# A change to a kernel

A Trainium2 kernel in Tile. Each change is traced through the code before it is run; then its result is given, and at the end why.

## The inputs

From the reference program:

~~~python
kernel_name = 'mk_conv_preact_d2_conv_nchw32_5b27bc'
~~~

The reference program's inputs, by name, type and shape:

~~~text
x: float32 [8, 32, 128, 128]
L0_conv_dct_w: float32 [256, 8, 1, 1]
L0_conv_w1: float32 [256, 256, 1, 1]
L0_conv_w2: float32 [256, 1, 3, 3]
L0_conv_w3: float32 [256, 256, 1, 1]
L0_conv_w4: float32 [256, 1, 3, 3]
L0_conv_w5: float32 [256, 256, 1, 1]
L0_conv_w6: float32 [256, 1, 3, 3]
L0_conv_inv_dct_w: float32 [256, 8, 1, 1]
L0_conv_agg_w: float32 [32, 256, 1, 1]
L1_conv_kernel: float32 [5, 5]
~~~

## The kernel

This version passes the check below. Parts that the changes do not touch are left out, as marked.

~~~python
from collections import deque
from contextlib import ExitStack
import concourse.bass as bass
import concourse.tile as tile
from concourse import mybir
from concourse._compat import with_exitstack
F32 = mybir.dt.float32
BF16 = mybir.dt.bfloat16
U32 = mybir.dt.uint32
AF = mybir.ActivationFunctionType
ALU = mybir.AluOpType
ORDERED = {mybir.EngineType.PE, mybir.EngineType.DVE, mybir.EngineType.Activation}
P = 128
C, K, H, W = 32, 8, 128, 128
CK = C * K
NO = 25
R = 8
NS = H // R
TW = 12
NT = 11
QW = TW + 4
HR = 38
HX = W + 4
SR = 6
EPS = 1e-5
C_ID = 2
C_B = 132
C_G = C_B + 152
C_G2 = C_G + 128
C_M32 = C_G2 + 32
C_M16 = C_M32 + 32
C_Q = C_M16 + 16
C_BASE = C_Q + 1
C_N = C_BASE + 4
# ... lines 35 to 51 left out
):
    nc = tc.nc
    NB = x.shape[0]
    const = ctx.enter_context(tc.tile_pool(name="const", bufs=1))
    keep = ctx.enter_context(tc.tile_pool(name="keep", bufs=1))
    xnp = ctx.enter_context(tc.tile_pool(name="xn", bufs=1))
    work = ctx.enter_context(tc.tile_pool(name="work", bufs=2))
    dram = ctx.enter_context(
        tc.tile_pool(name="dram", bufs=2, space=bass.MemoryType.DRAM)
    )
    ps_x = ctx.enter_context(
        tc.tile_pool(name="ps_x", bufs=5, space=bass.MemoryType.PSUM)
    )
    ps_d = ctx.enter_context(
        tc.tile_pool(name="ps_d", bufs=1, space=bass.MemoryType.PSUM)
    )
    def load_image(b, *engines):
        xn = xnp.tile([P, HR, HX], F32, name=f"xn_{b}", tag="xn")
        for rg in range(4):
            engine = engines[rg % len(engines)]
            s = slice(C * rg, C * (rg + 1))
            lo = 32 * rg - 3
            a, z = max(lo, 0), min(lo + HR, H)
            engine.dma_start(xn[s, a - lo : z - lo, 2 : 2 + W], x[b, :, a:z, :])
            for r in range(HR):
                y = lo + r
                if y < 0 or y >= H:
                    y = min(max(y, 0), H - 1)
                    engine.dma_start(
                        xn[s, r : r + 1, 2 : 2 + W], x[b, :, y : y + 1, :]
                    )
        return xn
    first = load_image(0, nc.scalar, nc.sync)
    cst = const.tile([P, C_N], F32, name="cst")
    nc.sync.dma_start(cst, consts)
    ident = cst[:, C_ID : C_ID + P]
    lw1 = const.tile([P, 2, CK], F32, name="lw1")
    lw3 = const.tile([P, 2, CK], F32, name="lw3")
    lw5 = const.tile([P, 2, CK], F32, name="lw5")
    ldct = const.tile([P, 2, 64], F32, name="ldct")
    lagg = const.tile([P, 2, C], F32, name="lagg")
    dwd = const.tile([P, 3, 2, 4, 3, C], F32, name="dwd")
    tb = [const.tile([P, 4, 4, W], F32, name=f"t{i}") for i in range(3)]
    tv = [const.tile([P, R + 2, W + 2], F32, name=f"tv{i}") for i in range(3)]
    for t in tv:
        nc.gpsimd.memset(t, 0.0)
    dwv = const.tile([P, 3, 9], F32, name="dwv")
    for n, w in enumerate((w2, w4, w6)):
        nc.sync.dma_start(dwv[:, n], w[P:CK].rearrange("p o a b -> p (o a b)"))
    band = const.tile([P, 5, P], F32, name="band")
    kb = const.tile([P, 25], F32, name="kb")
    ones = const.tile([C, P], F32, name="ones")
    nc.gpsimd.memset(ones, 1.0)
    neg = const.tile([P, 60], F32, name="neg")
    nc.vector.memset(neg, 0.0)
    nc.vector.tensor_copy(neg[:, 28:32], cst[:, C_B + 24 : C_B + 24 + P : 32])
    nplace = const.tile([P, 1], F32, name="nplace")
    nc.vector.tensor_scalar(nplace, cst[:, C_Q : C_Q + 1], -1.0, None, op0=ALU.mult)
    inner = const.tile([P, 2], F32, name="inner")
    for i in range(2):
        nc.vector.tensor_reduce(
            inner[:, i : i + 1],
            cst[:, C_M32 + 3 * i : C_M32 + C : 4],
            axis=mybir.AxisListType.X,
            op=ALU.add,
        )
    nc.vector.tensor_scalar(inner, inner, -1.0, 1.0, op0=ALU.mult, op1=ALU.add)
    with tc.tile_pool(name="setup", bufs=1) as sp:
        dwt = sp.tile([P, 3, 4, 9], F32, name="dwt")
        for n, w in enumerate((w2, w4, w6)):
# ... lines 122 to 127 left out
            for u in range(2):
                for dy in range(3):
                    s = slice(C * (u + dy), C * (u + dy + 1))
                    nc.gpsimd.tensor_tensor(
                        dwd[s, n, u],
                        cst[s, C_M32 : C_M32 + C]
                        .unsqueeze(1)
                        .unsqueeze(1)
                        .to_broadcast([C, 4, 3, C]),
                        dwt[s, n, :, 3 * dy : 3 * dy + 3].unsqueeze(3).to_broadcast([C, 4, 3, C]),
                        ALU.mult,
                    )
    xbp = ctx.enter_context(tc.tile_pool(name="xb", bufs=2))
    accp = ctx.enter_context(tc.tile_pool(name="acc", bufs=1))
    ps_dw = ctx.enter_context(
        tc.tile_pool(name="ps_dw", bufs=1, space=bass.MemoryType.PSUM)
    )
    dsum = keep.tile([P, R + 2, W + 2], F32, name="dsum")
    nc.gpsimd.memset(dsum, 0.0)
    held = set()
    xtd, xbd, idxd, x1d, stats = {}, {}, {}, {}, {}
    queues = {"D": deque(), "A": deque(), "P": deque(), "Q": deque()}
    PAIR = 1.95
    pairs = [0]
    now = [0]
    def push(task):
        want = next(task, None)
        if want:
            which, cost, *wait = want
            queues[which].append((cost, task, now[0] + (wait[0] if wait else 0)))
    def run(which, credit=1e9):
        q, took = queues[which], 0.0
        for _ in range(len(q) if which != "D" else 1000):
            i = next(
                (
                    i
                    for i, (c, _, at) in enumerate(q)
                    if at <= now[0] and (c != PAIR or pairs[0] < 2)
                ),
                None,
            )
            if i is None or took >= credit:
                break
            cost, task, _ = q[i]
            del q[i]
            took += cost
            pairs[0] += cost == PAIR
            push(task)
        if which == "Q":
            pairs[0] = 0
        return took
    def inverse_std(dst, var, tmp):
        nc.vector.tensor_scalar(tmp, var, EPS, None, op0=ALU.add)
        yield "A", 0
        nc.scalar.activation(tmp, tmp, AF.Sqrt)
        yield "D", 0.1
        nc.vector.reciprocal(dst, tmp)
    def group_stats(mv, name):
        lhsT = cst[:, C_G : C_G + P]
        mr = work.tile([P, 2], F32, name=f"mr_{name}", tag="mr")
        tmp = work.tile([P, 2], F32, name=f"tmp_{name}", tag="stmp")
        yield "P", 0
        pm = ps_x.tile([P, 512], F32, name=f"pm_{name}", tag="x")
# ... lines 191 to 198 left out
        pv = ps_x.tile([P, 512], F32, name=f"pv_{name}", tag="x")
# ... lines 200 to 204 left out
    def weights():
        natural, kc = {}, None
        for i, (name, w) in enumerate((("w1", w1), ("w3", w3), ("w5", w5))):
            t = accp.tile([P, 2, R * W // 2], F32, name=f"nat_{name}", tag=f"acc{i + 1}0")
# ... lines 209 to 212 left out
        kc = accp.tile([P, 2, R * W // 2], F32, name="w1_kc", tag="acc31")
# ... lines 214 to 219 left out
        for name, dst in (("w1", lw1), ("w3", lw3), ("w5", lw5)):
            for g in range(2):
                yield "P", 0
                ps = ps_x.tile([P, 512], F32, name=f"ps_{name}_{g}", tag="x")
# ... lines 224 to 230 left out
    def mixes():
        dq = work.tile([P, 2, K], F32, name="dq", tag="dq", bufs=1)
# ... lines 233 to 238 left out
        m8 = work.tile([P, 8], F32, name="m8", tag="m16", bufs=1)
        yield "D", 1.0, 10
        nc.vector.tensor_reduce(
            m8,
            cst[:, C_M32 : C_M32 + C].rearrange("p (a c) -> p c a", c=8),
            axis=mybir.AxisListType.X,
            op=ALU.add,
        )
        for m in range(2):
            nc.vector.tensor_tensor(
                ldct[:, m].rearrange("p (c i) -> p c i", i=K),
                m8.unsqueeze(2).to_broadcast([P, 8, K]),
                dq[:, m].unsqueeze(1).to_broadcast([P, 8, K]),
                ALU.mult,
            )
        iv = work.tile([P, 2, K], F32, name="iv", tag="iv", bufs=1)
        nc.sync.dma_start(iv, inv_w.rearrange("(m p) k a b -> p m (k a b)", p=P))
        ag = work.tile([C, CK], F32, name="ag", tag="xr")
        nc.sync.dma_start(ag, agg_w.rearrange("c i a b -> c (i a b)"))
        for m in range(2):
            yield "D", 0.5
            ib = work.tile([P, P], F32, name=f"ib_{m}", tag="xm")
            nc.vector.tensor_tensor(
                ib.rearrange("p (c k) -> p c k", k=K),
                cst[:, C_M16 : C_M16 + 16].unsqueeze(2).to_broadcast([P, 16, K]),
                iv[:, m].unsqueeze(1).to_broadcast([P, 16, K]),
                ALU.mult,
            )
            yield "P", 0
            ps = ps_x.tile([P, 512], F32, name=f"ps_ag_{m}", tag="x")[:, :C]
            nc.tensor.transpose(ps, ag[:, m * P : (m + 1) * P], ident[:C, :C])
            agt = work.tile([P, C], F32, name=f"agt_{m}", tag="agt")
            nc.scalar.copy(agt, ps)
            yield "P", 0
            ps2 = ps_x.tile([P, 512], F32, name=f"ps_ia_{m}", tag="x")[:, :C]
            nc.tensor.matmul(ps2, ib, agt, start=True, stop=True)
            nc.scalar.copy(lagg[:, m], ps2)
    def bands():
        nc.sync.dma_start(kb, k5.rearrange("a b -> (a b)").partition_broadcast(P))
        for dx in range(5):
            yield "D", 1.8
            nc.vector.tensor_scalar(
                band[:, dx], cst[:, 0:P], kb[:, dx : dx + 1], None, op0=ALU.mult
            )
            for i in range(1, 5):
                nc.vector.scalar_tensor_tensor(
                    band[:, dx],
                    cst[:, i : i + P],
                    kb[:, 5 * i + dx : 5 * i + dx + 1],
                    band[:, dx],
                    op0=ALU.mult,
                    op1=ALU.add,
                )
    def prep(b):
        xn = load_image(b, nc.gpsimd) if b else first
        yield "P", 0
        yield "D", 5.5
        st = work.tile([P, 8, 6], F32, name=f"st_{b}", tag="st")
        for i in range(8):
            nc.vector.bn_stats(
                st[:, i], xn[:, 3 + 4 * i : 7 + 4 * i, 2 : 2 + W]
            )
        mv = work.tile([P, 2], F32, name=f"mv_{b}", tag="mv")
        nc.vector.bn_aggr(mv, st.rearrange("p a b -> p (a b)"))
        yield "A", 0
        nc.scalar.copy(xn[:, :, 0:2], xn[:, :, 2:3].to_broadcast([P, HR, 2]))
        nc.scalar.copy(
            xn[:, :, 2 + W :], xn[:, :, 1 + W : 2 + W].to_broadcast([P, HR, 2])
        )
        mr = yield from group_stats(mv, f"a{b}")
        nc.vector.tensor_scalar(
            xn, xn, mr[:, 0:1], mr[:, 1:2], op0=ALU.subtract, op1=ALU.mult
        )
        push(sources(b, xn))
        idx = work.tile([P, 4, 8, K, 4], U32, name=f"idx_{b}", tag="idx", bufs=1)
        sq = dram.tile([NO // 2, 4, HR - 2, HX], F32, name=f"sq_{b}", tag="sq")
        for i in range((HR - 2) // SR):
            pd = ps_d.tile([P, SR // 2, HX], F32, name=f"pd_{b}_{i}", tag="pd")
            for aa in ((2, 4), (0, 0), (1, 1), (3, 2), (4, 3), (5, 5)):
                yield "D", PAIR
                push(squares(b, i, pd, xn, aa, sq, idx))
    def sources(b, xn):
        xl = dram.tile([H, W, C], F32, name=f"xl_{b}", tag="xl")
        for r in range(0, 32, 4):
            yield "P", 0
            pt = ps_x.tile([P, 4, P], F32, name=f"px_{b}_{r}", tag="x")
            for q in range(4):
                nc.tensor.transpose(pt[:, q], xn[:, 3 + r + q, 2 : 2 + W], ident)
            xs = work.tile([P, 4, P], F32, name=f"xs_{b}_{r}", tag="ct")
            nc.scalar.copy(xs, pt)
            for q in range(4):
                nc.gpsimd.dma_start(
                    xl.rearrange("(g r) x c -> r x g c", g=4)[r + q],
                    xs[:, q].rearrange("p (g c) -> p g c", c=C),
                )
        xt = xtd[b] = dram.tile([H, QW, NT, C], F32, name=f"xtd_{b}", tag="xtd")
        for j in range(QW):
            ta, tz = (1 if j < 2 else 0), (NT if j < 10 else NT - 1)
            xa = TW * ta + j - 2
            nc.gpsimd.dma_start(
                xt[:, j, ta:tz], xl[:, xa : xa + TW * (tz - ta - 1) + 1 : TW]
            )
        for ja, jz, t, at in ((0, 2, 0, 0), (10, QW, NT - 1, W - 1)):
            nc.gpsimd.dma_start(
                xt[:, ja:jz, t], xl[:, at : at + 1].to_broadcast([H, jz - ja, C])
            )
    def squares(b, i, pd, xn, aa, sq, idx):
        r0 = SR * i
        ds = []
        for e in range(2):
            o = 13 + 2 * aa[e] + e
            dy, dx = o // 5 - 2, o % 5 - 2
            ca, cz = max(0, -dx), min(HX, HX - dx)
            df = work.tile([P, SR, HX], F32, name=f"df_{b}_{i}_{o}", tag="df", bufs=4)
            nc.vector.tensor_sub(
                df[:, :, ca:cz],
                xn[:, r0 : r0 + SR, ca:cz],
                xn[:, r0 + dy : r0 + dy + SR, ca + dx : cz + dx],
            )
            ds.append((df, ca, cz))
        yield "A", 0
        for df, ca, cz in ds:
            nc.scalar.activation(df[:, :, ca:cz], df[:, :, ca:cz], AF.Square)
        yield "Q", 0
        for e in range(2):
            for h in range(2):
                df, ca, cz = ds[e]
                j = 2 * e + h
                nc.tensor.matmul(
                    pd[C * j : C * (j + 1), :, ca:cz],
                    neg[:, 28 - 4 * aa[e] : 60 - 4 * aa[e]],
                    df[:, SR // 2 * h : SR // 2 * (h + 1), ca:cz],
                    start=aa[0] == 2,
                    stop=aa[0] == 5,
                    skip_group_check=True,
                )
        if aa[0] < 5:
            return
        sm = work.tile([P, SR // 2, HX], F32, name=f"sm_{b}_{i}", tag="sm", bufs=1)
        nc.scalar.copy(sm, pd)
        for e in range(2):
            for h in range(2):
                j = 2 * e + h
                nc.gpsimd.dma_start(
                    sq[e::2, :, r0 + SR // 2 * h : r0 + SR // 2 * (h + 1)].rearrange(
                        "o g r x -> o g (r x)"
                    ),
                    sm[C * j : C * j + 24].rearrange("p r x -> p (r x)"),
                )
        q = {1: 0, 3: 1, 4: 2, 5: 3}.get(i)
        if q is not None:
            push(costs(b, q, sq, idx))
    def costs(b, i, sq, idx):
        yield "A", 0, 2
        while held:
            yield "A", 0, 1
        held.add(b)
        nc.gpsimd.dma_start(
            dsum[52:100, :, 1 : 1 + W],
# ... lines 398 to 407 left out
        v = work.tile([P, R, W + 2], F32, name=f"v_{b}_{i}", tag="v", bufs=1)
# ... lines 409 to 411 left out
        if i == 0:
            nc.vector.scalar_tensor_tensor(
                v[:, 0], dsum[:, 0], inner[:, 0:1], dsum[:, 1], op0=ALU.mult, op1=ALU.add
            )
        r1 = R - 1 if i == 3 else R
        nc.vector.tensor_add(v[:, :r1], v[:, :r1], dsum[:, 2 : 2 + r1])
        if i == 3:
            nc.vector.scalar_tensor_tensor(
                v[:, r1], dsum[:, R + 1], inner[:, 1:2], v[:, r1], op0=ALU.mult, op1=ALU.add
            )
        nc.vector.tensor_add(cost, v[:, :, 0:W], v[:, :, 1 : 1 + W])
        nc.vector.tensor_add(cost, cost, v[:, :, 2 : 2 + W])
        for h in range(0, R, 4):
            yield "P", 0
            pt = ps_x.tile([P, 4, P], F32, name=f"pt_{b}_{i}_{h}", tag="x")
            for q in range(4):
                nc.tensor.transpose(pt[:, q], cost[:, h + q], ident)
            if h:
                held.clear()
            ct = work.tile([P, 4, P], F32, name=f"ct_{b}_{i}_{h}", tag="ct")
            nc.scalar.copy(ct[:, :, 0 : 4 * NO], pt[:, :, 0 : 4 * NO])
            mx = work.tile([P, 16, K], F32, name=f"mx_{b}_{i}_{h}", tag="mx")
            for q in range(4):
                yield "D", 1.85
                y = 8 * i + h + q
                for rg in range(4):
                    c25 = ct[:, q, rg : rg + 4 * NO - 3 : 4]
                    nc.vector.max(mx[:, 4 * q + rg], c25)
                    nc.vector.max_index(
                        idx[:, rg, y // 4, :, y % 4], mx[:, 4 * q + rg], c25
                    )
        push(places(b, idx, i))
    def places(b, idx, i):
        if i == 0:
            idxd[b] = dram.tile([4, 8, K * 4, W], BF16, name=f"idxd_{b}", tag="idxd")
        yield "D", 2.6
        oc = work.tile([P, R, W + 2], F32, name=f"oc_{b}_{i}", tag="v", bufs=1)
        oc = oc.rearrange("p r w -> p (r w)")
        o, ct = oc[:, 0:256], oc[:, 256:512]
        nc.vector.tensor_copy(
            o.rearrange("p (g z) -> p g z", g=4),
            idx[:, :, 2 * i : 2 * i + 2].rearrange("p g s k y -> p g (s k y)"),
        )
        nc.vector.tensor_scalar(ct, o, 5.0, None, op0=ALU.is_ge)
        for lim in (10.0, 15.0, 20.0):
            nc.vector.scalar_tensor_tensor(ct, o, lim, ct, op0=ALU.is_ge, op1=ALU.add)
        nc.vector.scalar_tensor_tensor(o, ct, float(QW - 5), o, op0=ALU.mult, op1=ALU.add)
        o3 = o.rearrange("p (s y) -> p s y", y=4)
        nc.vector.tensor_tensor(
            o3,
            o3,
            cst[:, C_BASE : C_BASE + 4].unsqueeze(1).to_broadcast([P, 64, 4]),
            ALU.add,
        )
        yield "P", 0
        for h in range(2):
            pt = ps_x.tile([P, 512], F32, name=f"pi_{b}_{i}_{h}", tag="x")
            nc.tensor.transpose(pt[:, :P], o[:, h * P : (h + 1) * P], ident)
            li = work.tile([P, P], BF16, name=f"li_{b}_{i}_{h}", tag="li")
            nc.scalar.copy(li, pt[:, :P])
            nc.gpsimd.dma_start(
                idxd[b][2 * h : 2 * h + 2, 2 * i : 2 * i + 2].rearrange("g s k x -> g (s k) x"),
                li,
            )
        ready.add((b, i))
        if i == 3:
            ready.add(b)
    ready = set()
    xbs, xts, ibs, selss = {}, {}, {}, {}
    def gather_load(b, s4, g):
        if g == 0:
            xt = xts[b, s4] = work.tile([P, NT, C], F32, name=f"xt_{b}_{s4}", tag="xt", bufs=3)
            ys = [min(max(4 * s4 - 2 + r, 0), H - 1) for r in range(8)]
            if ys[7] - ys[0] == 7:
                nc.gpsimd.dma_start(
                    xt.rearrange("p t c -> p (t c)"),
                    xtd[b][ys[0] : ys[0] + 8].rearrange("r x t c -> (r x) (t c)"),
                )
            else:
                for r, y in enumerate(ys):
                    nc.gpsimd.dma_start(
                        xt[QW * r : QW * (r + 1)].rearrange("p t c -> p (t c)"),
                        xtd[b][y].rearrange("x t c -> x (t c)"),
                    )
        for k2 in range(2):
            ib = work.tile(
                [P, 2, 4, W], BF16, name=f"ib_{b}_{s4}_{g}_{k2}", tag="ib", bufs=5
            )
            k0 = 4 * g + 2 * k2
            nc.gpsimd.dma_start(
                ib.rearrange("p k y x -> p (k y x)"),
                idxd[b][s4 // 8, s4 % 8, 4 * k0 : 4 * k0 + 8]
                .rearrange("k x -> (k x)")
                .partition_broadcast(P),
            )
            ibs[b, s4, g, k2] = ib
    def gather_select(b, s4, g, k2=(0, 1)):
        for k2 in k2:
            sel = work.tile(
                [P, 2, 4, W], F32, name=f"sel_{b}_{s4}_{g}_{k2}", tag="sel", bufs=4
            )
            ib = ibs.pop((b, s4, g, k2))
            nc.scalar.activation(ib, ib, AF.Square, bias=nplace)
            nc.scalar.activation(sel, ib, AF.Relu, scale=-1.0, bias=1.0)
            selss[b, s4, g, k2] = sel
    def gather_pixels(b, s4, g):
        n, h = s4 // 2, s4 % 2
        if h == 0 and g == 0:
            xbs[b, n] = xbp.tile([P, 2, R, W], F32, name=f"xb_{b}_{n}", tag="xb")
        xb, xt = xbs[b, n], xts[b, s4]
        sels = [selss.pop((b, s4, g, k2)) for k2 in range(2)]
        pg = ps_x.tile([P, 4, W], F32, name=f"pg_{b}_{s4}_{g}", tag="x")
        for t in range(NT):
            xa, xz = TW * t, min(TW * (t + 1), W)
            for j in range(4):
                nc.tensor.matmul(
                    pg[C * j : C * (j + 1), :, xa:xz],
                    xt[:, t],
                    sels[j // 2][:, j % 2, :, xa:xz],
                    start=True,
                    stop=True,
                )
        nc.scalar.copy(xb[:, g, 4 * h : 4 * h + 4], pg)
        if h == 1 and g == 1:
            nc.gpsimd.dma_start(xbd[b][:, :, R * n : R * (n + 1)], xb)
    def rows_before_t(i, b, n):
        t = tb[i - 1]
        if n < NS:
            nc.sync.dma_start(t[0:64, :, 0], t[64:P, :, 3])
        else:
            nc.gpsimd.memset(t[0:64, :, 0], 0.0)
    def rows_before_v(i, b, n):
        v = tv[i - 1]
        if n < NS:
            nc.sync.dma_start(v[:, 0:2], v[:, R : R + 2])
        else:
            nc.gpsimd.memset(v[:, 0 : i + 1], 0.0)
    def pointwise_v(i, b, n, lhsT, src):
        v = tv[i - 1]
        if n == NS:
            nc.gpsimd.memset(v[:, i + 1 : 6], 0.0)
        r0, r1 = (i - 1 if n == 0 else 0), (R if n < NS else i - 1)
        for h in range(0, r1, 4):
            hr = min(4, r1 - h)
            ps = ps_x.tile([P, 4, W], F32, name=f"pv{i}_{b}_{n}_{h}", tag="x")
            for g in range(2):
                nc.tensor.matmul(
                    ps[:, :hr],
                    lhsT[:, g, P:CK],
# ... lines 561 to 564 left out
            a = max(h, r0)
            nc.scalar.copy(v[:, 2 + a : 2 + h + hr, 1 : 1 + W], ps[:, a - h : hr])
    def pointwise_t(i, b, n, lhsT, src):
        t = tb[i - 1]
        nb = 2 if n < NS else 1
        nr = 4 if n < NS else i - 1
        if n == NS and i == 1:
            nc.gpsimd.memset(t[:, :, 2], 0.0)
        else:
            for q in range(2):
                ps = ps_x.tile([P, 2, 2, W], F32, name=f"p{i}_{b}_{n}_{q}", tag="x")
                for e in range(2):
                    s = slice(C * (2 * q + e), C * (2 * q + e + 1))
                    for g in range(2):
                        rows = src(g)
                        for r in range(nr):
                            nc.tensor.matmul(
                                ps[C * r : C * (r + 1), e, :nb],
                                lhsT[:, g, s],
                                rows[:, r : r + 4 * nb - 3 : 4],
                                start=g == 0,
                                stop=g == 1,
                            )
                nc.scalar.copy(
                    t[: C * nr, 2 * q : 2 * q + 2, 2 : 2 + nb], ps[: C * nr, :, :nb]
                )
            for r in range(i - 1) if n == 0 else range(i - 1, 4) if n == NS else ():
                nc.gpsimd.memset(t[C * r : C * (r + 1), :, 2], 0.0)
        nc.sync.dma_start(t[64:P, :, 0:nb], t[0:64, :, 2 : 2 + nb])
        if nb == 2:
            nc.sync.dma_start(t[0:64, :, 1], t[64:P, :, 2])
    def depthwise_v(i, b, n):
        v = tv[i - 1]
        nr = R if n < NS else i
        out_ = accp.tile([P, R, W], F32, name=f"acc{i}_{b}_{n}_1", tag=f"acc{i}1")
        acc = out_[:, :nr]
        for k, (dy, dx) in enumerate(
            ((1, 1), (0, 0), (0, 1), (0, 2), (1, 0), (1, 2), (2, 0), (2, 1), (2, 2))
        ):
            tap = dwv[:, i - 1, 3 * dy + dx : 3 * dy + dx + 1]
            rows = v[:, dy : dy + nr, dx : dx + W]
            if k == 0:
                nc.scalar.activation(acc, rows, AF.Copy, scale=tap)
                yield out_
            else:
                nc.vector.scalar_tensor_tensor(
                    acc, rows, tap, acc, op0=ALU.mult, op1=ALU.add
                )
        yield
# ... lines 614 to 616 left out
    def depthwise_t(i, b, n):
        t = tb[i - 1].rearrange("p q (h k) w -> p q h k w", k=2)
        nb = 2 if n < NS else 1
        pt = [
            ps_dw.tile([P, 2, 2, W], F32, name=f"pw{i}_{b}_{n}_{u}", tag=f"dw{u}")
# ... lines 622 to 624 left out
        parts = ((1, 2), (0, 1)) if i != 2 and n < NS else ((0, 2),)
# ... lines 626 to 640 left out
        acc = accp.tile([P, R, W], F32, name=f"acc{i}_{b}_{n}_0", tag=f"acc{i}0")
        rows = acc.rearrange("p (k e) w -> p e k w", e=4)
# ... lines 643 to 649 left out
    def final_load(b, n):
# ... lines 651 to 654 left out
        xr = work.tile([P, 2 * W], F32, name=f"xr_{b}_{n}", tag="xr")
        xr = xr[:, : nr * nw].rearrange("p (r w) -> p r w", w=nw)
# ... lines 657 to 662 left out
        xf = xbp.tile([P, 2, R, W], F32, name=f"xf_{b}_{n}", tag="xf", bufs=1)
# ... lines 664 to 672 left out
    def final_dct(b, n, acc, xf, j0, j1):
        for r0 in range(0, R, 4):
            a, z = max(r0, j0), min(r0 + 4, j1)
            if a >= z:
                continue
            pc = [
                ps_x.tile([P, 4, W], F32, name=f"pc_{b}_{n}_{m}_{r0}", tag="x") for m in range(2)
            ]
            for h in range(2):
                for m in range(2):
                    o = 64 * ((h + m + 1) % 2)
                    nc.tensor.matmul(
                        pc[m][o : o + 64, : z - a],
                        ldct[64 * h : 64 * h + 64, m],
                        xf[64 * h : 64 * h + 64, m, a:z],
                        start=True,
                        stop=True,
                    )
            for m in range(2):
                nc.vector.tensor_mul(acc[m][:, a:z], acc[m][:, a:z], pc[m][:, : z - a])
    def final_add(b, n, acc, xr, j0, j1):
        ya = R * n - 3 + j0
        whole = j1 - j0 == R
        nr, nw = (2, W) if whole else (j1 - j0, C)
        pa = ps_x.tile([P, 512], F32, name=f"pa_{b}_{n}", tag="x")
        pa = pa[:, : nr * nw].rearrange("p (r w) -> p r w", w=nw)
        for m in range(2):
            for j in range(4):
                ra = 2 * j if whole else j0
                xa = 0 if whole else C * j
                nc.tensor.matmul(
                    pa[C * j : C * (j + 1)],
                    lagg[:, m],
                    acc[m][:, ra : ra + nr, xa : xa + nw],
                    start=m == 0,
                    stop=m == 1,
                )
        yield
        nc.vector.tensor_add(xr, xr, pa)
        nc.vector.bn_stats(stats[b][:, n], xr)
        for j in range(4):
            ra = ya + 2 * j if whole else ya
            xa = 0 if whole else C * j
            nc.gpsimd.dma_start(
                x1d[b][:, ra : ra + nr, xa : xa + nw], xr[C * j : C * (j + 1)]
            )
    def layer1(b):
        yield "D", 0.2
        mv = work.tile([P, 2], F32, name=f"mv1_{b}", tag="mv1")
        nc.vector.bn_aggr(mv, stats[b].rearrange("p a b -> p (a b)"))
        mr = yield from group_stats(mv, f"b{b}")
        dg = work.tile([C, 2, C], F32, name=f"dg_{b}", tag="dg")
# ... lines 725 to 729 left out
        pb = ps_x.tile([P, 512], F32, name=f"pb_{b}", tag="x")
# ... lines 731 to 733 left out
        bc = work.tile([P, 2, C], F32, name=f"bc_{b}", tag="bc")
        nc.scalar.copy(bc.rearrange("p a b -> p (a b)"), pb[:, : 2 * C])
        last = b == NB - 1
        if last:
            ends = xnp.tile([P, HR, HX], F32, name="ends", tag="xn")
# ... lines 739 to 741 left out
        def load(c):
            if last:
                m = work.tile([P, 2, 4, W], F32, name=f"xo_{c}", tag="sel", bufs=4)
                t = [ends[:, c // 4], ends[:, c // 4 + 1], m[:, 0], m[:, 1]]
            else:
                t = [
                    work.tile([P, 4, W], F32, name=f"{name}_{b}_{c}_{e}", tag=name)
# ... lines 749 to 758 left out
        def normalise(c):
            t = xys[c]
            for e in range(2):
                for i in range(4):
                    nc.vector.tensor_scalar(
                        t[3 - 2 * e][:, i],
                        t[e][:, i],
                        bc[:, 0, c + 4 * e + i : c + 4 * e + i + 1],
                        bc[:, 1, c + 4 * e + i : c + 4 * e + i + 1],
                        op0=ALU.subtract,
                        op1=ALU.mult,
                    )
        for c in range(0, C if last else 8, 8):
            load(c)
        push(middle(b, mr))
        for c in range(0, C, 8):
# ... lines 775 to 778 left out
            ps = [
                ps_x.tile([P, 4, W], F32, name=f"p5_{b}_{c}_{e}", tag="x") for e in range(2)
            ]
            t = xys.pop(c)
            for k, dx in enumerate((0, -2, -1, 1, 2)):
                xa, xz = max(0, -dx), min(W, W - dx)
                for h in range(2):
                    for e in range(2):
                        r, o = 64 * h, 64 * ((h + e) % 2)
                        nc.tensor.matmul(
                            ps[e][o : o + 64, :, xa:xz],
                            band[r : r + 64, dx + 2, r : r + 64],
                            t[3 - 2 * e][r : r + 64, :, xa + dx : xz + dx],
                            start=k == 0,
                            stop=k == 4,
                        )
            yield "D", 3.6 if last else 1.6
            if last and c + 8 < C:
                normalise(c + 8)
            for e in range(2):
                y = t[2 * e]
                nc.vector.tensor_add(y, y, ps[e])
                for a, z in ((0, 62), (66, P)):
# ... lines 802 to 804 left out
                    )
            if c + 8 < C and not last:
                yield "A", 0, 1
                load(c + 8)
        done.add((b, 0))
    def middle(b, mr):
        df = work.tile([P, SR, HX], F32, name=f"mid_{b}", tag="mid", bufs=1)
# ... lines 812 to 820 left out
        nc.vector.tensor_scalar(
# ... lines 822 to 825 left out
            op0=ALU.subtract,
            op1=ALU.mult,
        )
        for dy in range(5):
            if dy in (2, 4):
                yield "D", 2.0
            for dx in range(5):
                nc.vector.scalar_tensor_tensor(
# ... lines 834 to 836 left out
                    acc,
                    op0=ALU.mult,
                    op1=ALU.add,
                )
        for r in range(4):
            nc.gpsimd.dma_start(out[b, :, 62 + r], acc[C * r : C * (r + 1)])
        done.add((b, 1))
    done = set()
    steps = [(b, n) for b in range(NB) for n in range(NS + 1)]
    units = [
        (b, 2 * n + h, g) if n < NS else None
        for b, n in steps
        for h in range(2)
        for g in range(2)
    ]
    lws, funcs = (lw1, lw3, lw5), (AF.Relu, AF.Relu, AF.Sigmoid)
    accs, fins = {}, {}
    def unit(stage, u, *rest):
        if 0 <= u < len(units) and units[u]:
            if stage is gather_load:
                at = (units[u][0], units[u][1] % 8 // 2)
                until(lambda: at in ready, 4.0)
            stage(*units[u], *rest)
    def source(i, b, n):
        src = xbs.pop((b, n), None) if i == 1 else accs.pop((i - 1, b, n))
        return (lambda g: src[:, g]) if i == 1 else (lambda g: src[g])
    def end(b, n, xr, j0, j1):
        yield from final_add(b, n, accs.pop((3, b, n)), xr, j0, j1)
        if n == NS:
            push(layer1(b))
    total = 5.5 + 3.3 + 36 * 1.95 + 4 * 4.6 + 32 * 1.85 + 4 * 2.6 + 4 * 3.6 + 6.6
    owed = [0.0]
    def tick(b, i):
        now[0] += 1
        owed[0] += total / (NS - 2 if b else NS - 6) * (0.4 if i == 0 else 0.2)
        owed[0] -= run("D", owed[0]) if owed[0] > 0 else 0
        owed[0] = min(owed[0], 6.0)
    def turn(credit):
        now[0] += 1
        run("D", credit)
        run("A")
        run("P")
        run("Q")
    def until(cond, credit):
        while not cond():
            turn(credit)
    with tc.manual_schedule(engines=ORDERED):
# ... lines 884 to 886 left out
        xbd[0] = dram.tile([P, 2, H, W], F32, name="xbd_0", tag="xbd")
        for i in range(3):
            nc.gpsimd.memset(tb[i][0:64, :, 0], 0.0)
        for u in range(7):
            unit(gather_load, u)
            for _ in range({2: 3, 3: 1}.get(u, 0)):
                turn(4.0)
            unit(gather_select, u - 2)
            unit(gather_pixels, u - 3)
        u = 4
        dt = dv = kept = iter(())
        later = iter(())
        for s in range(len(steps) + 2):
            if s < len(steps):
                b, n = steps[s]
                if s == 2:
                    push(bands())
                if n == (0 if b else 4) and b + 1 < NB:
                    until(lambda: b in ready, 4.0)
                    push(prep(b + 1))
                if n == NS - 1 and b + 1 < NB:
                    until(lambda: b + 1 in ready, 4.0)
                    xbd[b + 1] = dram.tile([P, 2, H, W], F32, name=f"xbd_{b+1}", tag="xbd")
            for i in (3, 2, 1, 0):
# ... lines 911 to 913 left out
                if live:
                    bi, ni = steps[si]
                if live and i:
                    src = source(i, bi, ni)
                    pointwise_v(i, bi, ni, lws[i - 1], src)
                    new_v, new_t = depthwise_v(i, bi, ni), depthwise_t(i, bi, ni)
                    accs[i, bi, ni] = [None, next(new_v)]
                next(later, None)
                if live and not i:
                    if ni == 0:
                        x1d[bi] = dram.tile([C, H, W], F32, name=f"x1d_{bi}", tag="x1d")
                        stats[bi] = work.tile([P, NS + 1, 6], F32, name=f"stat_{bi}", tag="stat")
                    xr, xf, j0, j1 = fins.pop(si)
                run("P")
                if live and not i:
                    final_dct(bi, ni, accs[3, bi, ni], xf, j0, j1)
                run("Q")
                if s < len(steps):
                    unit(gather_select, u + 1, (0,))
                    unit(gather_load, u + 3)
                    tick(b, i)
                next(later, None)
                next(new_v, None)
                if live and i:
                    pointwise_t(i, bi, ni, lws[i - 1], src)
                next(kept, None)
                if s < len(steps):
                    unit(gather_pixels, u)
                next(dt, None)
                run("A")
                next(dv, None)
                if s < len(steps):
                    unit(gather_select, u + 1, (1,))
                    u += 1
                next(dt, None)
                kept, dv, dt = dv, new_v, new_t
                if live and not i:
                    later = end(bi, ni, xr, j0, j1)
                if not i and 0 <= s - 1 < len(steps):
                    fins[s - 1] = final_load(*steps[s - 1])
        next(kept, None)
        for _ in later:
            pass
        until(lambda: {(NB - 1, 0), (NB - 1, 1)} <= done, 4.0)
_INS = [
    "x",
# ... lines 960 to 970 left out
def _constants():
# ... lines 972 to 976 left out
    pair = (p % 32) // 2
    c[:, C_G : C_G + P] = (pair[:, None] == pair[None, :]) / 8.0
    c[:C, C_G2 : C_G2 + C] = (pair[:C, None] == pair[None, :C]) / 2.0
    c[p, C_M32 + p % 32] = 1.0
    c[p, C_M16 + p // 8] = 1.0
    c[:, C_Q] = p
    c[:, C_BASE : C_BASE + 4] = (p % TW)[:, None] + QW * np.arange(4)[None, :]
    return c
def kernel(**inputs):
    import numpy as _np
# ... lines 987 to 994 left out
    for name, a in given.items():
        a = _np.ascontiguousarray(a)
        arrays[f"in_{name}_dram"] = a
        args.append(
            nc.dram_tensor(
# ... lines 1000 to 1003 left out
    args.append(
        nc.dram_tensor("out_0_dram", shape, _mybir.dt.float32, kind="ExternalOutput").ap()
# ... lines 1006 to 1008 left out
    r = _run(nc, [arrays], core_ids=[0])
    return r.results[0]["out_0_dram"]
~~~

## The check

Each version is built for the chip and then run in the instruction-level simulator with its race detector on. The run must end, and the outputs must be finite and agree with the reference within bounds. A version can fail by a data race, a semaphore race, a deadlock, NaN or inf, wrong values, a read of memory that it has not written, or a refusal by the build. The simulator fills memory that was never written with NaN and refuses most reads of bytes that still belong to an earlier tile. Tile gives a tile its slot at its first write; tiles of one tag take their slots in the order in which the code first writes them, while other ready work may be reordered; a deadlock over slots is found when the kernel is built.

## Change 1, to the kernel above

~~~diff
--- before.py
+++ after.py
@@ -16,13 +16,15 @@
 NO = 25
 R = 8
 NS = H // R
-TW = 12
-NT = 11
+TW = 11
+NT = 12
+HW = W // 2
 QW = TW + 4
 HR = 38
 HX = W + 4
 SR = 6
 EPS = 1e-5
+NP = 3
 C_ID = 2
 C_B = 132
 C_G = C_B + 152
@@ -105,8 +107,24 @@
     neg = const.tile([P, 60], F32, name="neg")
     nc.vector.memset(neg, 0.0)
     nc.vector.tensor_copy(neg[:, 28:32], cst[:, C_B + 24 : C_B + 24 + P : 32])
+    place = cst[:, C_Q : C_Q + 1]
     nplace = const.tile([P, 1], F32, name="nplace")
-    nc.vector.tensor_scalar(nplace, cst[:, C_Q : C_Q + 1], -1.0, None, op0=ALU.mult)
+    nc.vector.tensor_scalar(nplace, place, -1.0, None, op0=ALU.mult)
+    ident_b = const.tile([P, P], BF16, name="ident_b")
+    nc.vector.tensor_copy(ident_b, ident)
+    half = const.tile([P, 1], F32, name="half")
+    base = const.tile([P, 4], F32, name="base")
+    nc.vector.tensor_scalar(half, place, float(HW), None, op0=ALU.is_ge)
+    nc.vector.scalar_tensor_tensor(
+        base,
+        half.to_broadcast([P, 4]),
+        -float(HW % TW),
+        cst[:, C_BASE : C_BASE + 4],
+        op0=ALU.mult,
+        op1=ALU.add,
+    )
+    nc.vector.tensor_scalar(half, base[:, 0:1], 0.0, float(TW), op0=ALU.is_lt, op1=ALU.mult)
+    nc.vector.tensor_scalar(base, base, half, None, op0=ALU.add)
     inner = const.tile([P, 2], F32, name="inner")
     for i in range(2):
         nc.vector.tensor_reduce(
@@ -318,30 +336,52 @@
                 yield "D", PAIR
                 push(squares(b, i, pd, xn, aa, sq, idx))
     def sources(b, xn):
-        xl = dram.tile([H, W, C], F32, name=f"xl_{b}", tag="xl")
+        xl = dram.tile([H, W, NP * C], BF16, name=f"xl_{b}", tag="xl")
         for r in range(0, 32, 4):
-            yield "P", 0
-            pt = ps_x.tile([P, 4, P], F32, name=f"px_{b}_{r}", tag="x")
-            for q in range(4):
-                nc.tensor.transpose(pt[:, q], xn[:, 3 + r + q, 2 : 2 + W], ident)
-            xs = work.tile([P, 4, P], F32, name=f"xs_{b}_{r}", tag="ct")
-            nc.scalar.copy(xs, pt)
-            for q in range(4):
+            rows = xn[:, 3 + r : 7 + r, 2 : 2 + W]
+            yield "A", 0
+            parts = [
+                work.tile([P, 4, W], BF16, name=f"part{s}_{b}_{r}", tag=f"part{s}", bufs=1)
+                for s in range(NP)
+            ]
+            rest = work.tile([P, 4, W], F32, name=f"rest_{b}_{r}", tag="rest", bufs=1)
+            nc.scalar.copy(parts[0], rows)
+            yield "D", 0.7
+            nc.vector.tensor_sub(rest, rows, parts[0])
+            yield "A", 0
+            nc.scalar.copy(parts[1], rest)
+            yield "D", 0.7
+            nc.vector.tensor_sub(parts[2], rest, parts[1])
+            for q0 in (0, 2):
+                yield "P", 0
+                pt = ps_x.tile([P, 2, 4, NP, C], BF16, name=f"px_{b}_{r}_{q0}", tag="x")
+                for q in range(2):
+                    for s in range(NP):
+                        nc.tensor.transpose(pt[:, q, :, s], parts[s][:, q0 + q], ident_b)
+                xs = work.tile([P, 2, 4, NP * C], BF16, name=f"xs_{b}_{r}_{q0}", tag="ct")
+                nc.scalar.copy(xs, pt.rearrange("p q g s c -> p q g (s c)"))
+                for q in range(2):
+                    nc.gpsimd.dma_start(
+                        xl.rearrange("(g r) x e -> r x g e", g=4)[r + q0 + q], xs[:, q]
+                    )
+        xt = xtd[b] = dram.tile([H, QW, NT, NP * C], BF16, name=f"xtd_{b}", tag="xtd")
+        for j in range(QW):
+            for f in range(2):
+                ta, tz = f * (NT // 2), (f + 1) * (NT // 2)
+                if j < 2 and f == 0:
+                    ta += 1
+                if HW * f + TW * (NT // 2 - 1) + j - 2 >= W:
+                    tz -= 1
+                xa = HW * f + TW * (ta - f * (NT // 2)) + j - 2
                 nc.gpsimd.dma_start(
-                    xl.rearrange("(g r) x c -> r x g c", g=4)[r + q],
-                    xs[:, q].rearrange("p (g c) -> p g c", c=C),
-                )
-        xt = xtd[b] = dram.tile([H, QW, NT, C], F32, name=f"xtd_{b}", tag="xtd")
-        for j in range(QW):
-            ta, tz = (1 if j < 2 else 0), (NT if j < 10 else NT - 1)
-            xa = TW * ta + j - 2
+                    xt[:, j, ta:tz], xl[:, xa : xa + TW * (tz - ta - 1) + 1 : TW]
+                )
+        jz = W + 2 - HW - TW * (NT // 2 - 1)
+        for ja, jz, t, at in ((0, 2, 0, 0), (jz, QW, NT - 1, W - 1)):
             nc.gpsimd.dma_start(
-                xt[:, j, ta:tz], xl[:, xa : xa + TW * (tz - ta - 1) + 1 : TW]
-            )
-        for ja, jz, t, at in ((0, 2, 0, 0), (10, QW, NT - 1, W - 1)):
-            nc.gpsimd.dma_start(
-                xt[:, ja:jz, t], xl[:, at : at + 1].to_broadcast([H, jz - ja, C])
-            )
+                xt[:, ja:jz, t], xl[:, at : at + 1].to_broadcast([H, jz - ja, NP * C])
+            )
+        sourced.add(b)
     def squares(b, i, pd, xn, aa, sq, idx):
         r0 = SR * i
         ds = []
@@ -443,7 +483,7 @@
         push(places(b, idx, i))
     def places(b, idx, i):
         if i == 0:
-            idxd[b] = dram.tile([4, 8, K * 4, W], BF16, name=f"idxd_{b}", tag="idxd")
+            idxd[b] = dram.tile([4, 8, 2, K * 4, HW], BF16, name=f"idxd_{b}", tag="idxd")
         yield "D", 2.6
         oc = work.tile([P, R, W + 2], F32, name=f"oc_{b}_{i}", tag="v", bufs=1)
         oc = oc.rearrange("p r w -> p (r w)")
@@ -460,7 +500,7 @@
         nc.vector.tensor_tensor(
             o3,
             o3,
-            cst[:, C_BASE : C_BASE + 4].unsqueeze(1).to_broadcast([P, 64, 4]),
+            base.unsqueeze(1).to_broadcast([P, 64, 4]),
             ALU.add,
         )
         yield "P", 0
@@ -469,22 +509,25 @@
             nc.tensor.transpose(pt[:, :P], o[:, h * P : (h + 1) * P], ident)
             li = work.tile([P, P], BF16, name=f"li_{b}_{i}_{h}", tag="li")
             nc.scalar.copy(li, pt[:, :P])
-            nc.gpsimd.dma_start(
-                idxd[b][2 * h : 2 * h + 2, 2 * i : 2 * i + 2].rearrange("g s k x -> g (s k) x"),
-                li,
-            )
+            for f in range(2):
+                nc.gpsimd.dma_start(
+                    idxd[b][i, 4 * h : 4 * h + 4, f],
+                    li[:, HW * f : HW * (f + 1)],
+                )
         ready.add((b, i))
         if i == 3:
             ready.add(b)
-    ready = set()
-    xbs, xts, ibs, selss = {}, {}, {}, {}
-    def gather_load(b, s4, g):
-        if g == 0:
-            xt = xts[b, s4] = work.tile([P, NT, C], F32, name=f"xt_{b}_{s4}", tag="xt", bufs=3)
+    ready, sourced = set(), set()
+    xbs, xts, ibs = {}, {}, {}
+    def gather_load(b, s4, f):
+        if f == 0:
+            xt = xts[b, s4] = work.tile(
+                [P, NT, NP * C], BF16, name=f"xt_{b}_{s4}", tag="xt", bufs=3
+            )
             ys = [min(max(4 * s4 - 2 + r, 0), H - 1) for r in range(8)]
             if ys[7] - ys[0] == 7:
                 nc.gpsimd.dma_start(
-                    xt.rearrange("p t c -> p (t c)"),
+                    xt[: 8 * QW].rearrange("p t c -> p (t c)"),
                     xtd[b][ys[0] : ys[0] + 8].rearrange("r x t c -> (r x) (t c)"),
                 )
             else:
@@ -493,46 +536,43 @@
                         xt[QW * r : QW * (r + 1)].rearrange("p t c -> p (t c)"),
                         xtd[b][y].rearrange("x t c -> x (t c)"),
                     )
-        for k2 in range(2):
-            ib = work.tile(
-                [P, 2, 4, W], BF16, name=f"ib_{b}_{s4}_{g}_{k2}", tag="ib", bufs=5
-            )
-            k0 = 4 * g + 2 * k2
-            nc.gpsimd.dma_start(
-                ib.rearrange("p k y x -> p (k y x)"),
-                idxd[b][s4 // 8, s4 % 8, 4 * k0 : 4 * k0 + 8]
-                .rearrange("k x -> (k x)")
-                .partition_broadcast(P),
-            )
-            ibs[b, s4, g, k2] = ib
-    def gather_select(b, s4, g, k2=(0, 1)):
-        for k2 in k2:
-            sel = work.tile(
-                [P, 2, 4, W], F32, name=f"sel_{b}_{s4}_{g}_{k2}", tag="sel", bufs=4
-            )
-            ib = ibs.pop((b, s4, g, k2))
+        ib = work.tile([P, K, 4, HW], BF16, name=f"ib_{b}_{s4}_{f}", tag="sel", bufs=4)
+        nc.gpsimd.dma_start(
+            ib.rearrange("p k y x -> p (k y x)"),
+            idxd[b][s4 % 8 // 2, s4 // 8 * 2 + s4 % 2, f].rearrange("k x -> (k x)").partition_broadcast(P),
+        )
+        ibs[b, s4, f] = ib
+    def gather_select(b, s4, f, part=None):
+        ib = ibs[b, s4, f]
+        if f == 0:
+            if part != 1:
+                nc.vector.tensor_scalar(ib, ib, place, None, op0=ALU.is_equal)
+            return
+        if part != 1:
             nc.scalar.activation(ib, ib, AF.Square, bias=nplace)
-            nc.scalar.activation(sel, ib, AF.Relu, scale=-1.0, bias=1.0)
-            selss[b, s4, g, k2] = sel
-    def gather_pixels(b, s4, g):
+        if part != 0:
+            nc.scalar.activation(ib, ib, AF.Relu, scale=-1.0, bias=1.0)
+    def gather_pixels(b, s4, f):
         n, h = s4 // 2, s4 % 2
-        if h == 0 and g == 0:
+        if h == 0 and f == 0:
             xbs[b, n] = xbp.tile([P, 2, R, W], F32, name=f"xb_{b}_{n}", tag="xb")
         xb, xt = xbs[b, n], xts[b, s4]
-        sels = [selss.pop((b, s4, g, k2)) for k2 in range(2)]
-        pg = ps_x.tile([P, 4, W], F32, name=f"pg_{b}_{s4}_{g}", tag="x")
-        for t in range(NT):
-            xa, xz = TW * t, min(TW * (t + 1), W)
-            for j in range(4):
-                nc.tensor.matmul(
-                    pg[C * j : C * (j + 1), :, xa:xz],
-                    xt[:, t],
-                    sels[j // 2][:, j % 2, :, xa:xz],
-                    start=True,
-                    stop=True,
-                )
-        nc.scalar.copy(xb[:, g, 4 * h : 4 * h + 4], pg)
-        if h == 1 and g == 1:
+        sel = ibs.pop((b, s4, f))
+        pg = ps_x.tile([P, 2, 4, HW], F32, name=f"pg_{b}_{s4}_{f}", tag="x")
+        for t in range(NT // 2):
+            xa, xz = TW * t, min(TW * (t + 1), HW)
+            for s in range(NP):
+                for j in range(4):
+                    nc.tensor.matmul(
+                        pg[C * j : C * (j + 1), :, :, xa:xz],
+                        xt[: 8 * QW, f * (NT // 2) + t, C * s : C * (s + 1)],
+                        sel[: 8 * QW, j : j + 5 : 4, :, xa:xz],
+                        start=s == 0,
+                        stop=s == NP - 1,
+                        skip_group_check=True,
+                    )
+        nc.scalar.copy(xb[:, :, 4 * h : 4 * h + 4, HW * f : HW * (f + 1)], pg)
+        if h == 1 and f == 1:
             nc.gpsimd.dma_start(xbd[b][:, :, R * n : R * (n + 1)], xb)
     def rows_before_t(i, b, n):
         t = tb[i - 1]
@@ -844,10 +884,10 @@
     done = set()
     steps = [(b, n) for b in range(NB) for n in range(NS + 1)]
     units = [
-        (b, 2 * n + h, g) if n < NS else None
+        (b, 2 * n + h, f) if n < NS else None
         for b, n in steps
         for h in range(2)
-        for g in range(2)
+        for f in range(2)
     ]
     lws, funcs = (lw1, lw3, lw5), (AF.Relu, AF.Relu, AF.Sigmoid)
     accs, fins = {}, {}
@@ -855,7 +895,7 @@
         if 0 <= u < len(units) and units[u]:
             if stage is gather_load:
                 at = (units[u][0], units[u][1] % 8 // 2)
-                until(lambda: at in ready, 4.0)
+                until(lambda: at in ready and at[0] in sourced, 4.0)
             stage(*units[u], *rest)
     def source(i, b, n):
         src = xbs.pop((b, n), None) if i == 1 else accs.pop((i - 1, b, n))
@@ -864,7 +904,7 @@
         yield from final_add(b, n, accs.pop((3, b, n)), xr, j0, j1)
         if n == NS:
             push(layer1(b))
-    total = 5.5 + 3.3 + 36 * 1.95 + 4 * 4.6 + 32 * 1.85 + 4 * 2.6 + 4 * 3.6 + 6.6
+    total = 5.5 + 3.3 + 8 * 1.4 + 36 * 1.95 + 4 * 4.6 + 32 * 1.85 + 4 * 2.6 + 4 * 3.6 + 6.6
     owed = [0.0]
     def tick(b, i):
         now[0] += 1
@@ -929,7 +969,7 @@
                     final_dct(bi, ni, accs[3, bi, ni], xf, j0, j1)
                 run("Q")
                 if s < len(steps):
-                    unit(gather_select, u + 1, (0,))
+                    unit(gather_select, u + 1, 0)
                     unit(gather_load, u + 3)
                     tick(b, i)
                 next(later, None)
@@ -943,7 +983,7 @@
                 run("A")
                 next(dv, None)
                 if s < len(steps):
-                    unit(gather_select, u + 1, (1,))
+                    unit(gather_select, u + 1, 1)
                     u += 1
                 next(dt, None)
                 kept, dv, dt = dv, new_v, new_t
~~~

### Trace

1. The hunks, in order.
- Constants: `TW` 12→11, `NT` 11→12, `HW = 64`, `QW = 15`, `NP = 3`. `_constants` follows `TW` and `QW` in `C_BASE`.
- Setup: new const tiles `ident_b` (BF16), `half`, `base`; `place` is a view of `cst`.
- `sources`: `xl` and `xtd` become BF16 with `NP * C` = 96 columns. New tags `part0..2` and `rest`. `pt` is a BF16 PSUM tile `[P, 2, 4, NP, C]`, tag `x`, written by `transpose(pt[:, q, :, s], ...)`. `xs` keeps tag `ct`. The column tiles split into two halves. New set `sourced`.
- `places`: `idxd` becomes `[4, 8, 2, 32, 64]`, is written as `[i, 4h:4h+4, f]`, and adds `base`.
- `gather_load`: `xt` is `[P, 12, 96]` BF16 with 120 partitions written. `ib` moves to tag `sel`, bufs 4.
- `gather_select`: in place on `ib`, VectorE for `f == 0`, ScalarE for `f == 1`.
- `gather_pixels`: `pg` is `[P, 2, 4, 64]` F32, tag `x`, with three accumulating matmuls per column tile.
- `units`, `unit`, `total` and the two `gather_select` calls: renamed index, `sourced` wait, budget, `part` 0 or 1.

2. Does `base` give the column within a half-row tile? `cst[p, C_BASE + y] = p % 11 + 15y`, and `HW % TW` = 9.
- p = 64: 9 − 9 = 0, correct.
- p = 66: 0 − 9 = −9, `is_lt` gives 11, result 2 = (66 − 64) % 11.
- p = 127: 6 − 9 + 11 = 8 = 63 % 11.
`half` is rewritten only after its first use, and every `base` column receives the same correction. The largest place is 10 + 45 + 15·4 + 4 = 119, below 120 and exact in bf16. Closed by `xt[: 8 * QW]`.

3. Are the split parts legal and sufficient? `parts[0]` = bf16(x), `rest` = x − parts[0] in F32, `parts[1]` = bf16(rest), `parts[2]` = bf16(rest − parts[1]). All operands are SBUF and start at partition 0, so no two inputs sit in different quadrants. Three 8-bit mantissas cover fp32. With `bufs=1`, the next `r` allocates only after this generator has issued the readers of the previous tiles, so no slot cycle forms.

4. Do the bf16 transposes land at their own addresses? `pt` holds 768 bf16 = 1536 bytes per partition, within one 2 KiB bank. `pt[:, q, :, s]` is 4 runs of 32 elements, with step 96 and start byte 768q + 192g + 64s. The Trainium skill, page "PSUM — Partial Sum Buffer", states that a 2-byte transpose writes pairs as words, is exact for even unit-step runs on 4-byte boundaries, and never accumulates. These runs qualify. The six transposes fill all 768 elements before `nc.scalar.copy(xs, ...)` reads them. Source partition 32g + c maps to `(g, s, c)`, matching `xl` row 32g + r.

5. Is `xtd` fully written and in bounds? For f = 0, j < 2: `ta` = 1 and `xa` = 9 + j; tile 0 comes from the edge copy `(0, 2, 0, 0)`. For f = 0, j = 14: the last column is 55 + 12 = 67. For f = 1, j = 0: `xa` = 62, last 117. The test 119 + j − 2 ≥ 128 holds for j ≥ 11, so `tz` = 11; the edge `jz` = 130 − 64 − 55 = 11 fills j = 11..14 of tile 11. At j = 10 the last column is 127. Every (j, t) has a writer, and `sourced` keeps `gather_load` after these writes in trace order.

6. Do the `idxd` indices agree? `o` columns are (g, s, k, y) = 64g + 32s + 4k + y. Half h holds g = 2h, 2h + 1, so the rows of `li` map to second index 4h + 2(g − 2h) + s = 2g + s. The reader uses `[s4 % 8 // 2, s4 // 8 * 2 + s4 % 2, f]`. For s4 = 0: [0, 0]. For s4 = 13: [2, 3], meaning g = 1, i = 2, s = 1, and 8 + 4 + 1 = 13. For s4 = 31: [3, 7]. `at` waits on the same i. No mismatch.

7. Does tag `sel` with 4 slots suffice? The prologue loads units 0, 1, 2, 3 before `gather_pixels(0)` frees one, then loads 4 after it: four live. In the loop with u = 4, load 7 joins 4, 5, 6, then `gather_pixels(4)` runs: four again. `layer1` also takes `sel` tiles `xo_c` when `last`, and `layer1(NB − 1)` is pushed at n == NS, after the last units. The lines of `load` and `layer1` that use them are partly left out. Both shapes are 4096 bytes. The printed lines show no cycle.

8. Space. New: `part0..2` 3 × 1024, `rest` 2048, `ident_b` 256, `half` 4 and `base` 16 bytes; `xt` grows from 3 × 1408 to 3 × 2304 (+2688). Tag `ib`, 5 × 2048 = 10240 bytes, is gone. The net change is negative.

9. Do the accumulation groups in `pg` survive? `pg` is 512 F32, one bank. The order per t is s = 0: j = 0..3 with `start`, then s = 1 and s = 2 without. Each j writes its own quadrant 32j..32j + 31. The same skill page states that a first matmul clears the written-bits of the bank only in the quadrants it writes, and that groups in different quadrants are independent. So j = 1's start leaves j = 0's bits set. The start for t + 1 clears the bits of tile t, whose sums are already complete and whose data stay. The Trainium skill, page "TensorE: Matmul & The Clock Gate", states that matmuls start and end in program order. The accumulation is right.

10. Are the matmul operands consistent? `lhsT` is `[120, 32]` BF16 and `rhs` is `sel[:120, j : j + 5 : 4, :, xa:xz]` BF16. For j = 3, `3:8:4` gives k = 3, 7, and k = 4g + j matches the earlier layout in `xb[:, g]`. The output is `[32, 2, 4, w]`, with w = 11 for t = 0..4 and 9 for t = 5 (55..64). That is three free dimensions on both sides, against two before. All matmuls use rows 0..119, so there is a single row tile. Unwritten partitions 120..127 of `xt` are never read, and the edge path writes 15r..15r + 15 up to 120. All 64 columns of `pg` are written before the copy.

11. Is each selection done once, before its read? For `f == 0`, `is_equal` against the F32 pointer `place` runs at `part` None or 0 and returns. For `f == 1`, Square runs at part 0 and Relu at part 1. The prologue selects units 0..4 whole; the loop begins at unit 5, and `gather_pixels(u)` follows both parts of u. Non-zero squares stay ≥ 1 in bf16, so Relu yields 0. The DMA fills all of `ib` first.

12. Weighing. No certain fault was found. What remains is a possible builder objection to the strided bf16 transpose output `pt[:, q, :, s]` or to the three-dimensional strided matmul, neither decided by the printed lines. The riskiest new access is the accumulation into `pg`, closed by `pg[C * j : C * (j + 1), :, :, xa:xz]` with `start=s == 0` inside the loop over t. The forecast is a pass, with a build refusal as the next most likely outcome.

Verdict before the run: it passes the check (chance of passing: 62 in 100).

### Result

The version deadlocked.

~~~text
DeadlockException: Deadlock detected!
Tile xn_3_26084 (needed by I-26085, InstDMACopy from kernel.py::77) is waiting for a slot of tag 'xn' of pool 'xn' (bufs=1); all of that tag's slots are held by xn_2_13667.
Tile xs_2_20_0_21390 (needed by I-21391, InstTensorCopy from kernel.py::362) is waiting for a slot of tag 'ct' of pool 'work' (bufs=2); all of that tag's slots are held by ct_2_1_4_20409, ct_2_2_0_21180.
Tile pv2_1_9_4_21548 (needed by I-21549, InstMatmult from kernel.py::598) is waiting for a slot of tag 'x' of pool 'ps_x' (bufs=5); all of that tag's slots are held by p3_1_8_0_21429, p3_1_8_1_21447, pg_1_22_0_21469, pv2_1_9_0_21544, px_2_20_0_21383.
Tile ib_1_24_1_21771 (needed by I-21772, InstDMACopy from kernel.py::540) is waiting for a slot of tag 'sel' of pool 'work' (bufs=4); all of that tag's slots are held by ib_1_22_1_21015, ib_1_23_0_21202, ib_1_23_1_21399, ib_1_24_0_21568.
Tile xt_1_25_21959 (needed by I-21960, InstDMACopy from kernel.py::529) is waiting for a slot of tag 'xt' of pool 'work' (bufs=3); all of that tag's slots are held by xt_1_22_20795, xt_1_23_21200, xt_1_24_21566.
Tile xf_1_9_22115 (needed by I-22116, InstDMACopy from kernel.py::709) is waiting for a slot of tag 'xf' of pool 'xb' (bufs=1); all of that tag's slots are held by xf_1_8_21355.
Tile xr_1_10_22910 (needed by I-22911, InstDMACopy from kernel.py::700) is waiting for a slot of tag 'xr' of pool 'work' (bufs=2); all of that tag's slots are held by xr_1_8_21350, xr_1_9_22110.
If the tiles on a line above must be live at the same time, raise bufs= for their tag or give some of them another tag.
  line 1047, in kernel: with _tile.TileContext(nc) as tc:
~~~

## Trying a fix

The message puts `xs_2_20_0` in wait for tag `ct` (bufs=2), held by `ct_2_1_4` and `ct_2_2_0`. In `costs`, each `ct` spans four `yield "D", 1.85` before its last `max_index`; `held.clear()` lets the next `costs` start meanwhile, so two can be live. `sources` once yielded only "P", eight times. Change 1 adds two `yield "D", 0.7` per `r`, queued among the `PAIR` tasks, so `r = 20` lands inside `costs` 1 and 2. The copy to `xs` then precedes, in the ordered engines' trace, the readers that would free a slot. The other lines, such as `pv2_1_9_4`, fit work stalled behind it. The repair can take `xs` out of that rotation. A separate tag does so without altering the trace; one slot suffices, since `xs` crosses no yield before its DMAs.

~~~diff
--- before.py
+++ after.py
@@ -359,5 +359,7 @@
                     for s in range(NP):
                         nc.tensor.transpose(pt[:, q, :, s], parts[s][:, q0 + q], ident_b)
-                xs = work.tile([P, 2, 4, NP * C], BF16, name=f"xs_{b}_{r}_{q0}", tag="ct")
+                xs = work.tile(
+                    [P, 2, 4, NP * C], BF16, name=f"xs_{b}_{r}_{q0}", tag="xs", bufs=1
+                )
                 nc.scalar.copy(xs, pt.rearrange("p q g s c -> p q g (s c)"))
                 for q in range(2):
~~~

Each `xs` now waits only for the DMAs of the preceding `xs`, all issued earlier, while `ct` serves `costs` alone, whose first-in order keeps two live. The tag adds 1536 bytes; change 1 had saved about 2100, so the total stays below the old one. The remaining risk is a later fault that the build never reached: the shifted "D" queue could let `oc` and `v` collide in tag `v`, or the simulator could find wrong values. A pass is likelier. Chance of passing: 77 in 100.

The patched version passed the check.

The run confirms that moving `xs` out of tag `ct` cures the deadlock for the check; the patched version was not run on a chip. All of change 1 stays. With `bufs=1` the copy into an `xs` must await the previous one's DMAs, an overlap that two slots could allow. "Each `xs` now waits only for the DMAs" is true of its slot alone: the copy also waits for its transposes. The suspected collision in tag `v` did not show.

## Why change 1 failed

The rule comes from the message and the code: `manual_schedule(engines=ORDERED)` keeps PE, VectorE and ScalarE in written order, so a tile's first write is sure of its slot when the readers that free it are written earlier. A reader written later, on another engine, frees the slot only if its engine can reach it without waiting for work behind the blocked write. Here the blocked write is a ScalarE copy, and the readers are `max_index` on VectorE. VectorE's queue also carries `depthwise_v`, which reads `acc` and `v` after ScalarE has written them. That this link closed the cycle is inferred, since the message lists only the tiles. The earlier kernel also had `tag="ct"` on `xs`, protected by timing. `sources` ended after 8 `run("P")` calls, while a second `costs` is pushed after 24 pairs, at most 2 per `run("Q")`, so about 12 rounds.

On a chip. The build stops while the instructions are being ordered, so no program exists and nothing reaches a chip.

The trace in hindsight. Step 1 recorded "`xs` keeps tag `ct`", and no later step returned to it. Step 3 closed slots only for the `bufs=1` tags ("so no slot cycle forms"), and step 7 counted only `sel`. The unchanged tag was assumed safe, although `sources` went from 8 yields to 6 per trip, 48 in all, 16 of them on the credit-limited "D" queue. That count would have shown an overlap with two `costs` as possible.

Steps 8 and 9 hold on recount. Step 12's "No certain fault was found" rested on the missing check. Its fallback, a refusal of the strided transpose or matmul, was unfounded, since the patched version keeps those lines and passes.

To carry over. When a change adds or moves yields in a generator whose tile shares a tag with another generator's tiles, recount how many tiles of that tag can be live at its first write against `bufs`. Include tiles whose readers are written only after later yields.
